# A change to a kernel

A Trainium2 kernel in raw Bass. Each change is traced through the code before it is run; then its result is given, and at the end why.

## The inputs

The reference program's inputs, by name, type and shape:

~~~text
x: float32 [64, 64, 256]
ctx_512: float32 [64, 64, 64]
L0_xattn_q_norm_w: float32 [256]
L0_xattn_k_norm_w: float32 [64]
L0_xattn_w_out: float32 [256, 256]
L0_ffn_input_ids: int32 [4, 128]
L0_ffn_gate_w: float32 [16, 256]
L0_ffn_gate_b: float32 [16]
L0_ffn_W1: float32 [16, 176, 256]
L0_ffn_W3: float32 [16, 176, 256]
L0_ffn_W2: float32 [16, 256, 176]
L0_ffn_Ws1: float32 [176, 256]
L0_ffn_Ws3: float32 [176, 256]
L0_ffn_Ws2: float32 [256, 176]
~~~

## The kernel

This version passes the check below. Parts that the changes do not touch are left out, as marked.

~~~python
import concourse.bass as bass
from concourse import mybir
from contextlib import ExitStack
RC = {"desc": 0, "tri": 16, "ia": 144, "ib": 160, "rev": 168, "tile": 200, "pos": 232, "blk": 240, "sel": 248}
def xattn_moe_kernel(
    nc: bass.Bass,
    x: bass.AP,
    ctx: bass.AP,
    wq_norm: bass.AP,
    wk_norm: bass.AP,
    w_out: bass.AP,
    gate_w: bass.AP,
    gate_b: bass.AP,
    w13: bass.AP,
    w2: bass.AP,
    ws13: bass.AP,
    ws2: bass.AP,
    const_rope: bass.AP,
    const_attn: bass.AP,
    const_pick: bass.AP,
    const_route: bass.AP,
    out: bass.AP,
):
    f32, bf16, i32 = mybir.dt.float32, mybir.dt.bfloat16, mybir.dt.int32
    ALU = mybir.AluOpType
    ACT = mybir.ActivationFunctionType
    AX = mybir.AxisListType
    P = 128
    TOK, D = x.shape
    TILES = TOK // P
    S = 64
    G, NH, NL, HD = 4, 2, 2, 16
    KV = G * HD
    E = gate_b.shape[-1]
    CAP = 128
    I2 = w13.shape[-1]
    I = I2 // 2
    IA, IB = 112, I - 112
    LN_EPS = 1e-5
    RMS_EPS = 1e-5
    FAR = 8192.0
    BLOCKS = TOK // 512
    LATE = 3
    WRING = 4
    with ExitStack() as ctx_all:
        def keep(stack, name, shape, dt):
            return stack.enter_context(nc.sbuf_tensor(name, shape, dt))
        def sem(name):
            return ctx_all.enter_context(nc.semaphore(name))
        z_rows = nc.dram_tensor("z_rows", [TOK, D], f32).ap()
        X = keep(ctx_all, "X", [P, TILES, D], f32)
        ZT = keep(ctx_all, "ZT", [P, 2, TOK], f32)
        ident = keep(ctx_all, "ident", [P, P], f32)
        GW = keep(ctx_all, "GW", [P, 2, 32], f32)
        WS13 = keep(ctx_all, "WS13", [P, 2, I2], f32)
        WS2 = keep(ctx_all, "WS2", [P, 2, D], f32)
        rc = keep(ctx_all, "rc", [P, const_route.shape[1]], f32)
        at = ExitStack()
        C = keep(at, "C", [P, TILES, KV], f32)
        ropec = keep(at, "ropec", [P, 2, P], f32)
        ropet = keep(at, "ropet", [P, 2, 3, P], f32)
        XH = keep(at, "XH", [P, 2, 2, D], f32)
        KH = keep(at, "KH", [P, 2, 2, P], f32)
        rp = keep(at, "rp", [P, 2, 3 * P], f32)
        QKT = keep(at, "QKT", [P, 2, 3, P], f32)
        KBD = keep(at, "KBD", [P, 2, 2, G * S], f32)
        wqn = keep(at, "wqn", [P, 2, NL], f32)
        wkn = keep(at, "wkn", [P, 2], f32)
        kmask = keep(at, "kmask", [P, G], f32)
        attc = keep(at, "attc", [P, const_attn.shape[1]], f32)
        pickf = keep(at, "pickf", [80, const_pick.shape[1]], f32)
        identb = keep(at, "identb", [P, P], bf16)
        pick = keep(at, "pick", [80, 8, P], bf16)
        WO = keep(at, "WO", [P, NL, D], f32)
        stats = keep(at, "stats", [P, 2, 3, 6], f32)
# ... lines 76 to 83 left out
        QA = keep(at, "QA", [P, 2, NH, 2, P], bf16)
        KA = keep(at, "KA", [P, 2, 2, G * S], bf16)
        MX = keep(at, "MX", [P, 2, 16], bf16)
        MM = keep(at, "MM", [80, 2, P], bf16)
        PT = keep(at, "PT", [P, 2, NH, 2, 2, P], f32)
        VBD = keep(at, "VBD", [P, 2, 2, 2, 2, HD], f32)
        logsum = keep(at, "logsum", [P, 2 * P], f32)
        rsum = keep(at, "rsum", [P, 2 * P], f32)
        OT = keep(at, "OT", [P, 2, NL, 2, S], f32)
        Z = keep(at, "Z", [P, 2, D], f32)
        at.close()
        ff = ctx_all.enter_context(ExitStack())
        GA = keep(ff, "GA", [P, 2, 2, 512], f32)
        UA = keep(ff, "UA", [P, 2, 2, 512], f32)
        H = keep(ff, "H", [P, 2, 2, 512], f32)
        DS = keep(ff, "DS", [P, 2, 512], f32)
        OUTB = keep(ff, "OUTB", [P, 2, 2, 512], f32)
        LS = keep(ff, "LS", [P, 2, 512], f32)
        W13 = keep(ff, "W13", [P, WRING, 2, I2], f32)
        W2 = keep(ff, "W2", [P, WRING, 2, D], f32)
        XG = keep(ff, "XG", [P, WRING, D], f32)
        GB = keep(ff, "GB", [P, E], f32)
        RW = [keep(ff, f"RW{i}", [P, TILES * E], f32) for i in range(7)]
        RS = [keep(ff, f"RS{i}", [P, TILES], f32) for i in range(4)]
        MB = keep(ff, "MB", [P, TILES * E], bf16)
# ... lines 109 to 113 left out
        HT = TILES // 4
        HN = HT * 2
        NV = 5
        OA = keep(ff, "OA", [P, 2, HN, 16, 8], bf16)
        OBE = keep(ff, "OBE", [P, HN, 8, 8], bf16)
        OBV = keep(ff, "OBV", [P, 2, HN, NV, 64], bf16)
# ... lines 120 to 130 left out
        XE = keep(ff, "XE", [P, 2, 2, P], f32)
        SE = keep(ff, "SE", [P, 2, 2, P], f32)
        HE = keep(ff, "HE", [P, 2, 2, P], f32)
        YE = keep(ff, "YE", [P, WRING, D], f32)
        PS = ctx_all.enter_context(nc.psum_tensor("PS", [P, 8, 512], f32))
        B = [PS[:, i, :] for i in range(8)]
        plain_ps, swap_ps, max_ps, sc_ps, pv_ps, mix_ps = B[0], B[1], (B[2], B[3]), (B[4], B[5]), B[6], B[7]
        mixb = mix_ps[:, 256:320].bitcast(bf16)
        x_in = [sem(f"x_in{i}") for i in range(4)]
        rope_in, attc_in, wout_in, ws_in, rc_in = (sem(n) for n in ("rope_in", "attc_in", "wout_in", "ws_in", "rc_in"))
        v_in = [sem(f"v_in{i}") for i in range(2)]
        zero_done, setup_pool = sem("zero_done"), sem("setup_pool")
        const_b, tables = sem("const_b"), sem("tables")
        stats_done, aggr_done, var_done = sem("stats_done"), sem("aggr_done"), sem("var_done")
        veps_done = sem("veps_done")
        rstd_done, xhat_done, khat_done = sem("rstd_done"), sem("xhat_done"), sem("khat_done")
        shift_done, swap_done = sem("shift_done"), sem("swap_done")
        qk_transposed, roped, qkt_done = sem("qk_transposed"), sem("roped"), sem("qkt_done")
        kbd_done = [sem(f"kbd_done{b}") for b in range(2)]
# ... lines 150 to 155 left out
        def after(eng, s, n):
            if not isinstance(n, int) or n > 0:
                eng.wait_ge(s, n)
        FIRST, LOOP0, LOOP1, LAST = -2, 8, 30, TILES + 7
        DRAIN = TILES + 1
        X_CHUNKS = [(0, 1), (1, 4), (4, 8), (8, TILES)]
        def pipeline(eng, body):
            for t in range(FIRST, LOOP0):
                body(t, t % 2, t // 2)
            with eng.Fori(0, (LOOP1 - LOOP0) // 2) as i:
                for p in range(2):
                    body(i * 2 + (LOOP0 + p), p, i + LOOP0 // 2)
            for t in range(LOOP1, LAST):
                body(t, t % 2, t // 2)
        def active(t, lag):
            return not isinstance(t, int) or 0 <= t - lag < TILES
        def x_loaded(eng, t, lag):
            if isinstance(t, int):
                for c, (lo, _) in enumerate(X_CHUNKS):
                    if t - lag == lo:
                        eng.wait_ge(x_in[c], 32)
        def key_blocks(eng, u, q, b):
            eng.wait_ge(qkt_done, u + 1)
            after(eng, scored, u - 1)
            after(eng, ka_done, u - 1)
            eng.tensor_tensor(KBD[:, q, b, :].rearrange("p (g k) -> p g k", g=G),
                              QKT[:, q, NL, b * S:(b + 1) * S].unsqueeze(1).to_broadcast([P, G, S]),
                              kmask[:, :].unsqueeze(2).to_broadcast([P, G, S]), ALU.mult).then_inc(kbd_done[b], 1)
        xe_ps, ge_ps, ye_bank = (B[6], B[7]), (B[5], B[0]), (B[1], B[2])
        block = ctx_all.enter_context(nc.Block())
        lg_done, ls_done, lt_done, l_done = sem("lg_done"), sem("ls_done"), sem("lt_done"), sem("l_done")
        rt = sem("rt")
        exp_done, ln_done, sqrt_done = sem("exp_done"), sem("ln_done"), sem("sqrt_done")
        mask_done, prefix_done, cnt_done = sem("mask_done"), sem("prefix_done"), sem("cnt_done")
# ... lines 190 to 203 left out
        def _(sp):
            x_v = x.rearrange("(n p) c -> p n c", p=P)
            c_v = ctx.rearrange("(n p) c -> p n c", p=P)
            def load_x(c):
                lo, hi = X_CHUNKS[c]
                sp.dma_start(C[:, lo:hi, :], c_v[:, lo:hi, :]).then_inc(x_in[c], 16)
                sp.dma_start(X[:, lo:hi, :], x_v[:, lo:hi, :]).then_inc(x_in[c], 16)
            load_x(0)
            sp.dma_start(ident[:, :], const_rope[:, 0:P]).then_inc(rope_in, 16)
            sp.dma_start(ropec[:, :, :], const_rope[:, P:3 * P].rearrange("p (a b) -> p a b", a=2)).then_inc(rope_in, 16)
            sp.dma_start(kmask[:, :], const_rope[:, 3 * P:3 * P + G]).then_inc(rope_in, 16)
            sp.dma_start(wqn[:, :, :], wq_norm).then_inc(rope_in, 16)
            sp.dma_start(wkn[:, :], wk_norm).then_inc(rope_in, 16)
            load_x(1)
            sp.dma_start(attc[:, :], const_attn).then_inc(attc_in, 16)
            sp.dma_start(pickf[:, :], const_pick).then_inc(attc_in, 16)
            load_x(2)
            sp.dma_start(WO[:, :, :], w_out).then_inc(wout_in, 16)
            load_x(3)
            sp.dma_start(rc[:, :], const_route).then_inc(rc_in, 16)
            sp.dma_start(WS13[:, :, :], ws13).then_inc(ws_in, 16)
            sp.dma_start(WS2[0:IA, 0, :], ws2[0:IA, :]).then_inc(ws_in, 16)
            sp.dma_start(WS2[0:IB, 1, :], ws2[IA:I, :]).then_inc(ws_in, 16)
            sp.dma_start(GW[:, :, 0:E], gate_w).then_inc(ws_in, 16)
            def body(t, p, i2):
                if active(t, 2):
                    u, q = t - 2, p
                    if isinstance(t, int) and t == 2:
                        sp.wait_ge(zero_done, 1)
                    after(sp, pv_done, u - 1)
                    for g2 in range(2):
                        for b in range(2):
                            sp.dma_start(VBD[g2 * S:(g2 + 1) * S, q, b, :, g2, :],
                                         ctx_v[u * 2 + b, :, :, g2, :]).then_inc(v_in[q], 16)
                if active(t, 6):
                    u, q = t - 6, p
                    sp.wait_ge(z_done, u + 1)
                    sp.dma_start(z_rows[bass.ds(u * P, P), :] if not isinstance(u, int) else z_rows[u * P:(u + 1) * P, :],
                                 Z[:, q, :]).then_inc(z_stored[q], 16)
# ... lines 243 to 245 left out
            sp.wait_ge(z_stored[1], 16 * (TILES // 2))
            sp.dma_start(GB[:, :], gate_b.to_broadcast([P, E])).then_inc(rc_in, 16)
            def load_w(e, r):
                sp.dma_start(W13[:, r, :, :], w13[e, :, :, :]).then_inc(w_in[r], 16)
                sp.dma_start(W2[0:IA, r, 0, :], w2[e, 0:IA, :]).then_inc(w_in[r], 16)
                sp.dma_start(W2[0:IB, r, 1, :], w2[e, IA:I, :]).then_inc(w_in[r], 16)
            for e in range(WRING):
                load_w(e, e)
            out_v = out.rearrange("(n j p) c -> n p j c", j=2, p=P)
            def store_res(n, k, slot, stored):
                sp.dma_start(out_v[n * 2 + k, :, :, :], OUTB[:, slot, k, :].rearrange("p (j c) -> p j c", j=2)).then_inc(stored, 16)
# ... lines 257 to 269 left out
        def _(pool):
# ... lines 271 to 275 left out
            def body(t, p, i2):
                if active(t, 1):
                    key_blocks(pool, t - 1, (p + 1) % 2, 1)
                if active(t, -1):
                    u, q = t + 1, (p + 1) % 2
                    pool.wait_ge(xhat_done, u + 1)
                    after(pool, qk_transposed, u - 1)
                    xs = XH[:, q, 0, :].rearrange("p (n h d) -> p n h d", h=2, d=8)
                    hs = XH[:, q, 1, :].rearrange("p (n h d) -> p n h d", h=2, d=8)
                    for h in range(2):
                        pool.tensor_tensor(hs[:, :, 1 - h, :], xs[:, :, h, :], zero[:, :].unsqueeze(1).to_broadcast([P, 16, 8]), ALU.add).then_inc(swap_done, 1)
                lo = 0 if active(t, -2) else 2
                hi = 3 if active(t, 6) else 2
                if lo < hi:
                    q = (p + 1) % 2
                    if lo == 0:
                        pool.wait_ge(var_done, (t + 3) * 3)
                    if hi == 3:
                        pool.wait_ge(z_var, (t - 5) * 2)
                    after(pool, z_done, t - 7)
                    pool.tensor_tensor(rstd[:, q, lo:hi], var_in[:, q, lo:hi], neghalf[:, lo:hi], ALU.pow).then_inc(rstd_done, 1)
                    pool.wait_ge(rstd_done, t + 3)
                    pool.tensor_tensor(shift[:, q, lo:hi], negmean[:, q, lo:hi], rstd[:, q, lo:hi], ALU.mult).then_inc(shift_done, 1)
                if active(t, 0):
                    u, q = t, p
                    pool.wait_ge(roped, (u + 1) * 2)
                    after(pool, scored, u - 1)
                    after(pool, qa_done, (u - 1) * 2)
                    after(pool, kbd_done[0], u - 1)
                    pool.tensor_tensor(QKT[:, q, :, :].rearrange("p a b -> p (a b)"), rp[:, 0, :], rp[:, 1, :], ALU.add).then_inc(qkt_done, 1)
            def block_h(m, q):
                pool.wait_ge(silu_done, m * 4 + 4)
                after(pool, dn_done, m - 1)
                pool.tensor_tensor(H[0:IA, q, 0, :], GA[0:IA, q, 0, :], UA[0:IA, q, 0, :], ALU.mult).then_inc(h_done, 1)
                pool.tensor_tensor(H[0:IB, q, 1, :], GA[0:IB, q, 1, :], UA[0:IB, q, 1, :], ALU.mult).then_inc(h_done, 1)
            def block_res(m, first):
                for k in range(2):
                    pool.wait_ge(dn_copied, m * 2 + (k + 1))
                    if not first:
                        pool.wait_ge(res_stored[k], m * 16)
                    pool.tensor_tensor(OUTB[:, 0, k, :].rearrange("p (j c) -> p j c", j=2),
                                       DS[:, k, :].rearrange("p (j c) -> p j c", j=2),
                                       X[:, bass.ds(m * 4 + 2 * k, 2), :] if not isinstance(m, int) else X[:, m * 4 + 2 * k:m * 4 + 2 * k + 2, :],
                                       ALU.add).then_inc(res_done, 1)
            def body_and_ffn(t, p, i2):
                body(t, p, i2)
                if isinstance(t, int) and t == DRAIN + 4:
                    pool.wait_ge(scored, TILES)
                    block_h(0, 0)
# ... lines 325 to 332 left out
            def gather(e):
                if e >= WRING:
                    pool.wait_ge(xe_t, e - WRING + 1)
                pool.indirect_dma_start(out=XG[:, e % WRING, :], out_offset=None, in_=z_rows,
                                        in_offset=bass.IndirectOffsetOnAxis(ap=idx[:, e:e + 1], axis=0)).then_inc(xg_in[e % WRING], 16)
            block_h(BLOCKS - 2, 0)
            pool.wait_ge(lists_done, 2)
# ... lines 340 to 349 left out
            for e in range(E):
# ... lines 351 to 355 left out
                pool.indirect_dma_start(out=out, out_offset=bass.IndirectOffsetOnAxis(ap=idx[:, e:e + 1], axis=0),
                                        in_=YE[:, e % WRING, :], in_offset=None, compute_op=ALU.add).then_inc(added, 16)
            pool.wait_ge(added, 16 * E)
        @block.scalar
        def _(act):
            nc.scalar.preload_act_table_set("natural_log_exp_and_others")
            def constants():
                act.wait_ge(rope_in, 80)
                act.activation(identb[:, :], ident[:, :], ACT.Copy).then_inc(const_b, 1)
                act.wait_ge(attc_in, 32)
                act.activation(pick[:, :, :].rearrange("p a b -> p (a b)"), pickf[:, :], ACT.Copy).then_inc(const_b, 1)
                for q in range(2):
                    for b in range(2):
                        act.activation(KA[S:P, q, b, :], attc[S:P, 0:256], ACT.Copy).then_inc(const_b, 1)
                        for nh in range(NH):
                            act.activation(QA[S:P, q, nh, b, :], attc[S:P, 256:384], ACT.Copy).then_inc(const_b, 1)
                    act.activation(MM[0:S, q, :], attc[0:S, 384:512], ACT.Copy).then_inc(const_b, 1)
            def body(t, p, i2):
                if active(t, -1):
                    u, q = t + 1, (p + 1) % 2
                    act.wait_ge(shift_done, t + 2)
                    after(act, qk_transposed, u - 1)
                    after(act, swap_done, (u - 1) * 2)
                    act.activation(XH[:, q, 0, :], X[:, u, :], ACT.Identity, bias=shift[:, p, 0:1], scale=rstd[:, p, 0:1]).then_inc(xhat_done, 1)
                if isinstance(t, int) and t == 0:
                    constants()
                if active(t, 2):
                    u, q = t - 2, p
                    act.wait_ge(max_transposed, u + 1)
                    after(act, scored, u - 1)
                    act.activation(MM[S:S + 16, q, :], mixb[0:16, :], ACT.Copy, scale=-1.0).then_inc(mm_done, 1)
                if active(t, 7):
                    u = t - 7
                    act.wait_ge(z_transposed, u + 1)
                    zt = ZT[:, :, bass.ds(u * P, P)] if not isinstance(u, int) else ZT[:, :, u * P:(u + 1) * P]
                    act.activation(zt, mix_ps[:, 0:2 * P].rearrange("p (a b) -> p a b", a=2), ACT.Copy).then_inc(zt_done, 1)
                if active(t, 1):
                    u, q = t - 1, (p + 1) % 2
                    for b in range(2):
                        act.wait_ge(kbd_done[b], u + 1)
                    after(act, max_scored, u - 1)
                    act.activation(KA[0:S, q, :, :], KBD[0:S, q, :, :], ACT.Copy).then_inc(ka_done, 1)
                if active(t, 6):
                    u, q = t - 6, p
                    act.wait_ge(shift_done, t + 3)
                    after(act, z_transposed, u - 1)
                    if not isinstance(u, int):
                        act.wait_ge(z_stored[q], (i2 - 3) * 16)
                    elif u >= 2:
                        act.wait_ge(z_stored[q], 16 * (u // 2))
                    act.activation(Z[:, q, :], X[:, u, :], ACT.Identity, bias=shift[:, 1 - q, 2:3], scale=rstd[:, 1 - q, 2:3]).then_inc(z_done, 1)
                if active(t, 2):
                    u, q = t - 2, p
                    act.wait_ge(scored, u + 1)
                    after(act, pv_done, u - 1)
                    act.activation(PT[:, q, :, :, :, :].rearrange("p n a b c -> p (n a b c)"),
                                   PS[:, 4:6, :].rearrange("p n c -> p (n c)"), ACT.Exp).then_inc(probs_done, 1)
                if active(t, 0):
                    u, q = t, p
                    act.wait_ge(qkt_done, u + 1)
                    after(act, max_scored, u - 1)
                    for nh in range(NH):
                        act.activation(QA[0:S, q, nh, :, :].rearrange("p b (nl s) -> p b nl s", nl=NL),
                                       QKT[nh * S:(nh + 1) * S, q, 0:NL, :].rearrange("p nl (b s) -> p b nl s", b=2),
                                       ACT.Copy).then_inc(qa_done, 1)
                if active(t, 3):
                    u = t - 3
                    act.wait_ge(pv_done, u + 1)
                    act.activation(logsum[:, :], pv_ps[:, 2 * P:4 * P], ACT.Ln).then_inc(log_done, 1)
                    act.wait_ge(log_done, u + 1)
                    after(act, ot_done, u)
                    act.activation(rsum[:, :], logsum[:, :], ACT.Exp, scale=-1.0).then_inc(rsum_done, 1)
            def block_silu(m, q, bank=0):
                act.wait_ge(gu_done, m * 3 + 3)
                after(act, h_done, (m - 1) * 2)
                act.activation(GA[0:IA, q, 0, :], B[bank][0:IA, :], ACT.Silu).then_inc(silu_done, 1)
                act.activation(UA[0:IA, q, 0, :], B[bank + 1][0:IA, :], ACT.Copy).then_inc(silu_done, 1)
                act.activation(GA[0:IB, q, 1, :], B[bank + 2][0:IB, :], ACT.Silu).then_inc(silu_done, 1)
                act.activation(UA[0:IB, q, 1, :], B[bank + 2][IB:2 * IB, :], ACT.Copy).then_inc(silu_done, 1)
            def block_dn(m):
                act.wait_ge(dn_done, m + 1)
                after(act, res_done, m * 2)
                for k in range(2):
                    act.activation(DS[:, k, :], B[3 + k][:, :], ACT.Copy).then_inc(dn_copied, 1)
            def body_and_ffn(t, p, i2):
                body(t, p, i2)
                if isinstance(t, int) and t == DRAIN + 1:
                    nc.scalar.preload_act_table_set("silu_and_others")
                elif isinstance(t, int) and t == DRAIN + 3:
                    act.wait_ge(roped, TILES * 2)
                    block_silu(0, 0)
# ... lines 447 to 463 left out
                    q = r % 2
                    act.wait_ge(ge_done, n * WRING + (r + 1))
                    act.activation(SE[0:IA, q, 0, :], ge_ps[q][0:IA, 0:P], ACT.Silu).then_inc(se_done, 1)
                    act.activation(SE[0:IB, q, 1, :], ge_ps[q][0:IB, 2 * P:3 * P], ACT.Silu).then_inc(se_done, 1)
        @block.tensor
        def _(pe):
            pe.wait_ge(rope_in, 80)
            def body(t, p, i2):
                if active(t, 0):
                    u, q = t, p
                    pe.wait_ge(swap_done, (u + 1) * 2)
                    pe.wait_ge(khat_done, (u + 1) * 3)
                    after(pe, roped, u * 2)
# ... lines 477 to 480 left out
                    last.then_inc(qk_transposed, 1)
                def score(nh):
                    u, q = t - 2, p
                    rows = slice(nh * S, (nh + 1) * S)
                    for b in range(2):
                        for gp in range(2):
                            col = (b * 2 + gp) * P
                            pe.matmul(sc_ps[nh][:, col:col + P], KBD[rows, q, b, gp * P:(gp + 1) * P],
                                      QKT[rows, q, 0:NL, b * S:(b + 1) * S], start=(b == 0 and gp == 0), stop=False,
                                      skip_group_check=True)
# ... lines 491 to 498 left out
                    for c in range(2):
                        last = pe.transpose(mix_ps[:, c * P:(c + 1) * P], Z[:, q, c * P:(c + 1) * P], ident[:, :])
                    last.then_inc(z_transposed, 1)
                if active(t, 2):
                    u, q = t - 2, p
                    pe.wait_ge(max_done, u + 1)
                    pe.transpose(mixb[0:16, 0:P], MX[:, q, :], identb[:, :]).then_inc(max_transposed, 1)
                if active(t, 2):
                    score(1)
                    pe.wait_ge(mm_done, t - 1)
                    for nh in range(NH):
                        for b in range(2):
                            for gp in range(2):
                                col = (b * 2 + gp) * P
                                last = pe.matmul(sc_ps[nh][:, col:col + P], pick[:, (nh * 2 + b) * 2 + gp, :], MM[:, p, :],
                                                 start=False, stop=True, skip_group_check=True)
                    last.then_inc(scored, 1)
                if active(t, 1):
                    u, q = t - 1, (p + 1) % 2
                    if isinstance(t, int) and u == 0:
                        pe.wait_ge(const_b, 16)
                    pe.wait_ge(ka_done, u + 1)
                    pe.wait_ge(qa_done, (u + 1) * 2)
                    after(pe, max_done, u)
                    for nh in range(NH):
                        for b in range(2):
                            last = pe.matmul(max_ps[nh][:, b * 256:(b + 1) * 256], QA[:, q, nh, b, :], KA[:, q, b, :],
# ... lines 526 to 545 left out
                if active(t, 4):
                    u, q = t - 4, p
                    if isinstance(t, int) and u == 0:
                        pe.wait_ge(wout_in, 16)
                    pe.wait_ge(ot_done, u + 1)
                    if active(t, 2):
# ... lines 552 to 560 left out
            GU = ((0, IA), (IA, 2 * IA), (2 * IA, I2))
            def gu_part(m, k, bank):
                cols = slice(m * 512, (m + 1) * 512)
                lo, hi = GU[k]
                for c in range(2):
                    last = pe.matmul(B[bank][0:hi - lo, :], WS13[:, c, lo:hi], ZT[:, c, cols], start=(c == 0), stop=(c == 1))
                last.then_inc(gu_done, 1)
            def body_and_ffn(t, p, i2):
                if isinstance(t, int) and t >= DRAIN:
                    part = t - DRAIN
                    if part == 0:
                        pe.wait_ge(ws_in, 64)
                        pe.wait_ge(zt_done, 8)
                        pe.wait_ge(roped, TILES * 2)
# ... lines 575 to 596 left out
            def block_gu(m):
                pe.wait_ge(silu_done, 4 if m == 2 else m * 4)
                for k in range(3):
                    gu_part(m, k, k)
            def block_down(m, q):
                pe.wait_ge(h_done, m * 2 + 2)
                if m > BLOCKS - LATE:
                    pe.wait_ge(late_res_done, (m - (BLOCKS - LATE)) * 2)
                else:
                    after(pe, dn_copied, m * 2)
                for j in range(4):
                    o = B[3 + j // 2][:, (j % 2) * D:(j % 2 + 1) * D]
                    pe.matmul(o, H[0:IA, q, 0, j * P:(j + 1) * P], WS2[0:IA, 0, :], start=True, stop=False)
                    last = pe.matmul(o, H[0:IB, q, 1, j * P:(j + 1) * P], WS2[0:IB, 1, :], start=False, stop=True)
                last.then_inc(dn_done, 1)
            def prefix():
                pe.wait_ge(mask_done, 3)
                pe.matmul(B[5][:, :], trib[:, :], MB[:, :], start=True, stop=False, skip_group_check=True)
                for i in range(TILES - 1):
                    later = B[5][:, (i + 1) * E:TILES * E].rearrange("p (n e) -> p n e", e=E)
                    rep = MB[:, i * E:(i + 1) * E].unsqueeze(1).to_broadcast([P, TILES - 1 - i, E])
                    pe.matmul(later, onesb[:, :], rep, start=False, stop=(i == TILES - 2), skip_group_check=True)
                pe.matmul(B[6][:, :], onesb[:, :], MB[:, :], start=True, stop=True).then_inc(prefix_done, 1)
            def dispatch(c):
                pe.wait_ge(hot_done, c + 1)
                for i in range(HT):
                    for h, bank in ((0, B[7]), (1, B[5])):
                        last = pe.matmul(bank[:, 0:NV * 64], OA[:, c % 2, i * 2 + h, :, :].rearrange("p a e -> p (a e)"),
                                         OBV[:, c % 2, i * 2 + h, :, :].rearrange("p v b -> p (v b)"),
                                         start=(c == 0 and i == 0), stop=(c == 3 and i == HT - 1), skip_group_check=True)
                last.then_inc(dispatched, 1)
            def lists():
                pe.wait_ge(lay_done, 1)
                for hv in range(4):
                    h, v = hv // 2, hv % 2
                    last = pe.matmul(B[6][:, v * E + h * 8:v * E + h * 8 + 8], lay[:, hv, :, :].rearrange("p b a -> p (b a)"),
                                     rc[:, RC["blk"]:RC["blk"] + 8], start=True, stop=True)
                last.then_inc(listed, 1)
# ... lines 635 to 654 left out
            def expert_t(n, r):
                q = r % 2
                pe.wait_ge(xg_in[r], n * 16 + 16)
                e = n * WRING + r
                after(pe, xe_done, e - 1)
                for c in range(2):
                    last = pe.transpose(xe_ps[q][:, c * P:(c + 1) * P], XG[:, r, c * P:(c + 1) * P], ident[:, :])
                last.then_inc(xe_t, 1)
            def expert_gu(n, r):
                q = r % 2
                e = n * WRING + r
                pe.wait_ge(w_in[r], n * 48 + 48)
                pe.wait_ge(xe_done, e + 1)
                after(pe, he_done, (e - 1) * 2)
                for k, (lo, hi) in enumerate(((0, IA), (IA, 2 * IA), (2 * IA, I2))):
                    for c in range(2):
                        last = pe.matmul(ge_ps[q][0:hi - lo, k * P:(k + 1) * P], W13[:, r, c, lo:hi], XE[:, q, c, :],
                                         start=(c == 0), stop=(c == 1))
                last.then_inc(ge_done, 1)
            def expert_down(n, r):
                q = r % 2
                e = n * WRING + r
                pe.wait_ge(he_done, e * 2 + 2)
                after(pe, ye_done, e - 1)
                pe.matmul(ye_bank[q][:, 0:D], HE[0:IA, q, 0, :], W2[0:IA, r, 0, :], start=True, stop=False)
                pe.matmul(ye_bank[q][:, 0:D], HE[0:IB, q, 1, :], W2[0:IB, r, 1, :], start=False, stop=True).then_inc(ye_ps, 1)
            def experts(n):
                for r in range(WRING):
                    if r < WRING - 1:
                        expert_t(n, r + 1)
                    else:
                        expert_t(n + 1, 0) if not (isinstance(n, int) and n == E // WRING - 1) else None
                    if isinstance(n, int) and n == 0 and r < 2:
                        expert_gu(0, 1) if r else expert_down(0, 0)
                        continue
                    expert_gu(n, r)
                    if r > 0:
                        expert_down(n, r - 1)
                    elif not (isinstance(n, int) and n == 0):
                        expert_down(n - 1, WRING - 1)
# ... lines 695 to 699 left out
            with pe.Fori(1, E // WRING - 1) as n:
                experts(n)
            experts(E // WRING - 1)
            expert_down(E // WRING - 1, WRING - 1)
        @block.vector
        def _(dve):
            dve.memset(negmean[:, :, :], 0.0).then_inc(tables, 1)
            dve.wait_ge(tables, 1)
            def rope_tables():
                dve.wait_ge(rope_in, 80)
                for v in range(2):
                    for nl in range(NL):
                        dve.tensor_scalar(ropet[:, v, nl, :], ropec[:, v, :], wqn[:, v, nl:nl + 1], HD ** -0.5, ALU.mult, ALU.mult).then_inc(tables, 1)
                    dve.tensor_scalar(ropet[:, v, NL, :], ropec[:, v, :], wkn[:, v:v + 1], None, ALU.mult).then_inc(tables, 1)
                dve.wait_ge(tables, 7)
            def body(t, p, i2):
                rolled = not isinstance(t, int)
                q = (p + 1) % 2
                def stats_ready():
                    if active(t, -2):
                        dve.wait_ge(stats_done, (t + 3) * 2)
                    if active(t, 6):
                        dve.wait_ge(z_stats, t - 5)
# ... lines 723 to 741 left out
                if active(t, 4):
# ... lines 743 to 747 left out
                    dve.tensor_tensor(OT[:, p, :, :, :].rearrange("p nl b s -> p b nl s"),
                                      pv_ps[:, 0:2 * P].rearrange("p (b nl s) -> p b nl s", b=2, nl=NL),
                                      rsum[:, :].rearrange("p (b nl s) -> p b nl s", b=2, nl=NL), ALU.mult).then_inc(ot_done, 1)
                if active(t, -2):
                    dve.wait_ge(aggr_done, (t + 3) * 2)
                    after(dve, shift_done, t + 1)
                    dve.tensor_scalar(veps[:, q:q + 1], mv[:, q, 1, 1:2], RMS_EPS, None, ALU.add).then_inc(veps_done, 1)
                    dve.tensor_scalar(var_in[:, q, 0:1], mv[:, q, 0, 1:2], 1.0 + RMS_EPS, LN_EPS * RMS_EPS, ALU.mult, ALU.add).then_inc(var_done, 1)
                    dve.tensor_scalar(negmean[:, q, 0:1], mv[:, q, 0, 0:1], -1.0, None, ALU.mult).then_inc(var_done, 1)
                if active(t, 6):
                    dve.wait_ge(z_aggr, t - 5)
                    after(dve, shift_done, t + 1)
                    dve.tensor_scalar(var_in[:, q, 2:3], mv[:, q, 2, 1:2], LN_EPS, None, ALU.add).then_inc(z_var, 1)
                    dve.tensor_scalar(negmean[:, q, 2:3], mv[:, q, 2, 0:1], -1.0, None, ALU.mult).then_inc(z_var, 1)
                if active(t, -2):
                    dve.wait_ge(veps_done, t + 3)
# ... lines 764 to 771 left out
                if active(t, 0):
# ... lines 773 to 775 left out
                    for v, bank in ((0, plain_ps), (1, swap_ps)):
                        dve.tensor_tensor(rp[:, v, :], bank[:, 0:3 * P], ropet[:, v, :, :].rearrange("p a b -> p (a b)"), ALU.mult).then_inc(roped, 1)
                if active(t, -1):
                    u, q = t + 1, (p + 1) % 2
                    dve.wait_ge(rstd_done, u + 1)
                    cv = C[:, u, :].unsqueeze(1).to_broadcast([P, 2, KV])
                    dve.tensor_scalar(KH[:, q, 0, :].rearrange("p (a c) -> p a c", a=2), cv, rstd[:, p, 1:2], None, ALU.mult).then_inc(khat_done, 1)
                    cs = C[:, u, :].rearrange("p (g h d) -> p g h d", h=2, d=8)
                    ks = KH[:, q, 1, :].rearrange("p (a g h d) -> p a g h d", a=2, h=2, d=8)
                    for h in range(2):
                        dve.tensor_scalar(ks[:, :, :, 1 - h, :], cs[:, :, h, :].unsqueeze(1).to_broadcast([P, 2, G, 8]),
                                          rstd[:, p, 1:2], None, ALU.mult).then_inc(khat_done, 1)
                if active(t, 1):
                    u, q = t - 1, (p + 1) % 2
# ... lines 790 to 793 left out
            N = TILES * E
            step = [0]
            def link(ins):
                step[0] += 1
                ins.then_inc(rt, 1)
                dve.wait_ge(rt, step[0])
            def rcc(name, n):
                return rc[:, RC[name]:RC[name] + n]
            def te(ap):
                return ap.rearrange("p (n e) -> p n e", e=E)
            def per_tile(ap):
                return ap.unsqueeze(2).to_broadcast([P, TILES, E])
            def per_expert(ap):
                return ap.unsqueeze(1).to_broadcast([P, TILES, E])
# ... lines 808 to 810 left out
            L = RW[0]
# ... lines 812 to 815 left out
            dve.wait_ge(l_done, 2)
            dve.wait_ge(rc_in, 32)
            link(dve.scalar_tensor_tensor(out=RW[1][:, :], in0=L[:, :], scalar=-1.0, in1=L[:, :], op0=ALU.mult, op1=ALU.min))
            ex, lg, sr = RW[2], RW[3], RW[4]
# ... lines 820 to 840 left out
            M = RW[3]
# ... lines 842 to 874 left out
            def quarter(t, c, n):
                return t[:, c * HN * 8:(c + 1) * HN * 8].rearrange("p (n e) -> p n e", e=8).unsqueeze(2).to_broadcast([P, HN, n, 8])
            for c in range(4):
# ... lines 878 to 886 left out
                dve.tensor_scalar(OBV[:, c % 2, :, 4, :], OBE[:, :, :, :].rearrange("p n b e -> p n (b e)"),
                                  rcc("pos", 1), None, ALU.mult).then_inc(hot_done, 1)
                dve.wait_ge(hot_done, c + 1)
            dve.wait_ge(dispatched, 4)
# ... lines 891 to 899 left out
            dve.tensor_tensor(lay[:, :, :, :].rearrange("p v b a -> p (v b) a"),
                              dr[:, :, :].rearrange("p v b -> p (v b)").unsqueeze(2).to_broadcast([P, 32, 16]),
                              rcc("sel", 16).unsqueeze(1).to_broadcast([P, 32, 16]), ALU.mult).then_inc(lay_done, 1)
            dve.wait_ge(listed, 1)
            dve.tensor_copy(idx[:, :], B[6][:, 0:E]).then_inc(lists_done, 1)
            dve.tensor_copy(wslot[:, :], B[6][:, E:2 * E]).then_inc(lists_done, 1)
            dve.wait_ge(lists_done, 2)
            def late_res(n):
                m = BLOCKS - LATE + n
                dve.wait_ge(dn_done, m + 1)
                if n == 1:
                    for k in range(2):
                        dve.wait_ge(res_stored[k], (BLOCKS - LATE) * 16)
                elif n >= 2:
                    dve.wait_ge(late_stored[n - 2], 32)
                for k in range(2):
                    dve.tensor_tensor(OUTB[:, (n + 1) % 2, k, :].rearrange("p (j c) -> p j c", j=2),
                                      B[3 + k][:, :].rearrange("p (j c) -> p j c", j=2),
                                      X[:, m * 4 + 2 * k:m * 4 + 2 * k + 2, :], ALU.add).then_inc(late_res_done, 1)
            def xe(e, r):
                q = r % 2
                dve.wait_ge(xe_t, e + 1)
                after(dve, ge_done, e - 1)
                dve.tensor_copy(XE[:, q, :, :].rearrange("p a b -> p (a b)"), xe_ps[q][:, 0:2 * P]).then_inc(xe_done, 1)
            def he(e, r):
                q = r % 2
                dve.wait_ge(se_done, e * 2 + 2)
                after(dve, ye_ps, e - 1)
                dve.tensor_tensor(HE[0:IA, q, 0, :], ge_ps[q][0:IA, P:2 * P], SE[0:IA, q, 0, :], ALU.mult).then_inc(he_done, 1)
                dve.tensor_tensor(HE[0:IB, q, 1, :], ge_ps[q][IB:2 * IB, 2 * P:3 * P], SE[0:IB, q, 1, :], ALU.mult).then_inc(he_done, 1)
            def ye(e, r):
                q = r % 2
                dve.wait_ge(ye_ps, e + 1)
                after(dve, added, (e - WRING + 1) * 16)
                dve.tensor_scalar(YE[:, r, :], ye_bank[q][:, 0:D], wslot[:, bass.ds(e, 1)] if not isinstance(e, int) else wslot[:, e:e + 1], None, ALU.mult).then_inc(ye_done, 1)
            def experts(n, first=False, last=False):
                for r in range(WRING):
                    e = n * WRING + r
                    if not (last and r == WRING - 1):
                        xe(e + 1, (r + 1) % WRING)
                    if first and r == 0:
                        ye(0, 0)
                    else:
                        he(e, r)
                    if not (first and r < 2):
                        ye(e - 1, (r - 1) % WRING)
# ... lines 946 to 949 left out
            late_res(2)
            experts(0, first=True)
            with dve.Fori(1, E // WRING - 1) as n:
                experts(n)
            experts(E // WRING - 1, last=True)
            ye(E - 1, WRING - 1)
_INS = ["x", "ctx", "wq_norm", "wk_norm", "w_out", "gate_w", "gate_b", "w13", "w2", "ws13", "ws2",
        "const_rope", "const_attn", "const_pick", "const_route"]
def _constants(np):
    p = np.arange(128)
    pos = np.arange(64)
    inv = (np.float32(1.0) / np.float32(10000.0) ** (np.arange(0, 16, 2, dtype=np.float32) / np.float32(16))).astype(np.float32)
    ang = np.outer(inv[p % 8], np.tile(pos, 2).astype(np.float32)).astype(np.float32)
    sign = np.where(p % 16 < 8, -1.0, 1.0)[:, None]
    kmask = (p[:, None] % 64 // 16 == np.arange(4)[None, :])
    rope = np.concatenate([np.eye(128), np.cos(ang), np.sin(ang) * sign, kmask], 1)
    attn = np.zeros((128, 544))
    j = np.arange(64)[:, None]
    attn[64:, 0:256] = np.tile(np.where(pos[None, :] > j, -1e30, 0.0), (1, 4))
    attn[64:, 256:384] = np.tile(np.eye(64), (1, 2))
    attn[:64, 384:512] = np.tile(np.where(j > pos[None, :], -1e30, 0.0), (1, 2))
    attn[:, 512:544] = p[:, None] // 64 == np.arange(32)[None, :] // 16
    pick = np.zeros((80, 8, 2, 64))
    pick[:64] = np.eye(64)[:, None, None, :]
    for blk in range(8):
        nb, gp = blk // 2, blk % 2
        for g2 in range(2):
            pick[64 + nb * 4 + gp * 2 + g2, blk, g2, :] = 1.0
    route = np.zeros((128, 264))
    tok = np.arange(32)[None, :] * 128 + p[:, None]
    route[:, RC["desc"]:RC["desc"] + 16] = 16 - np.arange(16)
    route[:, RC["tri"]:RC["tri"] + 128] = p[:, None] < p[None, :]
    route[:, RC["ia"]:RC["ia"] + 16] = np.arange(16)
    route[:, RC["ib"]:RC["ib"] + 8] = np.arange(8)
    route[:, RC["rev"]:RC["rev"] + 32] = 127 - tok
    route[:, RC["tile"]:RC["tile"] + 32] = np.arange(32)
    route[:, RC["pos"]] = p
    route[:, RC["blk"]:RC["blk"] + 8] = p[:, None] % 8 == np.arange(8)[None, :]
    route[:, RC["sel"]:RC["sel"] + 16] = p[:, None] // 8 == np.arange(16)[None, :]
    return {"const_rope": rope, "const_attn": attn, "const_pick": pick.reshape(80, 1024), "const_route": route}
def kernel(**inputs):
# ... lines 991 to 994 left out
    order = np.arange(256).reshape(4, 2, 2, 16).transpose(2, 1, 0, 3).reshape(-1)
    swap = order.reshape(-1, 2, 8)[:, ::-1].reshape(-1)
    kv = np.arange(64)
    kvswap = kv.reshape(-1, 2, 8)[:, ::-1].reshape(-1)
    def rows(w):
        return w[order].reshape(2, 128, -1).transpose(1, 0, 2)
    def gate_up(w1, w3):
        return rows(np.concatenate([w1[:112], w3[:112], w1[112:], w3[112:]], 0).T)
    wq, wk = a["L0_xattn_q_norm_w"], a["L0_xattn_k_norm_w"]
    arrays = {
        "x": a["x"].reshape(4096, 256)[:, order],
        "ctx": a["ctx_512"].reshape(4096, 64),
        "wq_norm": np.stack([wq[order].reshape(2, 128), wq[swap].reshape(2, 128)]).transpose(2, 0, 1),
        "wk_norm": np.stack([np.tile(wk[kv], 2), np.tile(wk[kvswap], 2)], 1),
        "w_out": rows(a["L0_xattn_w_out"].T[:, order]),
        "gate_w": rows(a["L0_ffn_gate_w"].T),
        "gate_b": a["L0_ffn_gate_b"].reshape(1, 16),
        "w13": np.stack([gate_up(a["L0_ffn_W1"][e], a["L0_ffn_W3"][e]) for e in range(16)]),
        "w2": a["L0_ffn_W2"].transpose(0, 2, 1)[:, :, order],
        "ws13": gate_up(a["L0_ffn_Ws1"], a["L0_ffn_Ws3"]),
# ... lines 1015 to 1019 left out
    for name in _INS:
        v = np.ascontiguousarray(arrays[name])
        feed[name] = v
        args.append(nc.dram_tensor(name, v.shape, mybir.dt.from_np(v.dtype), kind="ExternalInput").ap())
    args.append(nc.dram_tensor("out", (4096, 256), mybir.dt.float32, kind="ExternalOutput").ap())
# ... lines 1025 to 1029 left out
~~~

## The check

Each version is built for the chip and then run in the instruction-level simulator with its race detector on. The run must end, and the outputs must be finite and agree with the reference within bounds. A version can fail by a data race, a semaphore race, a deadlock, NaN or inf, wrong values, a read of memory that it has not written, or a refusal by the build. The simulator fills memory that was never written with NaN and refuses most reads of bytes that still belong to an earlier tile. The race detector takes semaphore waits and drains, with what follows from them, as order. Queue order serves between TensorE's matmuls and transposes, except in the row-tile case below; on another engine it does not order a compute instruction's write after an earlier compute instruction's read, whatever the distance. It also counts as data races, when nothing orders them, two engines on one PSUM bank and 32-partition quadrant, reads included; two matmuls from different row tiles of one tiling mode into one bank and quadrant; and two Pool instructions in which different Q7 cores both read or both write the same 16 partitions, the cores being counted from each operand's start partition. A wait on an engine's compute instruction covers its earlier compute instructions. Most reads of SBUF or PSUM bytes last written under another tensor's name are refused, padding included.

## Change 1, to the kernel above

~~~diff
--- before.py
+++ after.py
@@ -6,8 +6,7 @@
     nc: bass.Bass,
     x: bass.AP,
     ctx: bass.AP,
-    wq_norm: bass.AP,
-    wk_norm: bass.AP,
+    qk_norm: bass.AP,
     w_out: bass.AP,
     gate_w: bass.AP,
     gate_b: bass.AP,
@@ -40,6 +39,7 @@
     RMS_EPS = 1e-5
     FAR = 8192.0
     BLOCKS = TOK // 512
+    WARM = 7
     LATE = 3
     WRING = 4
     with ExitStack() as ctx_all:
@@ -57,16 +57,14 @@
         rc = keep(ctx_all, "rc", [P, const_route.shape[1]], f32)
         at = ExitStack()
         C = keep(at, "C", [P, TILES, KV], f32)
-        ropec = keep(at, "ropec", [P, 2, P], f32)
+        ropec = keep(at, "ropec", [P, 2 * P + G], f32)
         ropet = keep(at, "ropet", [P, 2, 3, P], f32)
         XH = keep(at, "XH", [P, 2, 2, D], f32)
         KH = keep(at, "KH", [P, 2, 2, P], f32)
         rp = keep(at, "rp", [P, 2, 3 * P], f32)
         QKT = keep(at, "QKT", [P, 2, 3, P], f32)
         KBD = keep(at, "KBD", [P, 2, 2, G * S], f32)
-        wqn = keep(at, "wqn", [P, 2, NL], f32)
-        wkn = keep(at, "wkn", [P, 2], f32)
-        kmask = keep(at, "kmask", [P, G], f32)
+        qkn = keep(at, "qkn", [P, 2, NL + 1], f32)
         attc = keep(at, "attc", [P, const_attn.shape[1]], f32)
         pickf = keep(at, "pickf", [80, const_pick.shape[1]], f32)
         identb = keep(at, "identb", [P, P], bf16)
@@ -137,10 +135,10 @@
         plain_ps, swap_ps, max_ps, sc_ps, pv_ps, mix_ps = B[0], B[1], (B[2], B[3]), (B[4], B[5]), B[6], B[7]
         mixb = mix_ps[:, 256:320].bitcast(bf16)
         x_in = [sem(f"x_in{i}") for i in range(4)]
-        rope_in, attc_in, wout_in, ws_in, rc_in = (sem(n) for n in ("rope_in", "attc_in", "wout_in", "ws_in", "rc_in"))
+        ident_in, rope_in, attc_in, wout_in, ws_in, rc_in = (sem(n) for n in ("ident_in", "rope_in", "attc_in", "wout_in", "ws_in", "rc_in"))
         v_in = [sem(f"v_in{i}") for i in range(2)]
         zero_done, setup_pool = sem("zero_done"), sem("setup_pool")
-        const_b, tables = sem("const_b"), sem("tables")
+        const_b, tables, warm_in = sem("const_b"), sem("tables"), sem("warm_in")
         stats_done, aggr_done, var_done = sem("stats_done"), sem("aggr_done"), sem("var_done")
         veps_done = sem("veps_done")
         rstd_done, xhat_done, khat_done = sem("rstd_done"), sem("xhat_done"), sem("khat_done")
@@ -180,7 +178,7 @@
             after(eng, ka_done, u - 1)
             eng.tensor_tensor(KBD[:, q, b, :].rearrange("p (g k) -> p g k", g=G),
                               QKT[:, q, NL, b * S:(b + 1) * S].unsqueeze(1).to_broadcast([P, G, S]),
-                              kmask[:, :].unsqueeze(2).to_broadcast([P, G, S]), ALU.mult).then_inc(kbd_done[b], 1)
+                              ropec[:, 2 * P:2 * P + G].unsqueeze(2).to_broadcast([P, G, S]), ALU.mult).then_inc(kbd_done[b], 1)
         xe_ps, ge_ps, ye_bank = (B[6], B[7]), (B[5], B[0]), (B[1], B[2])
         block = ctx_all.enter_context(nc.Block())
         lg_done, ls_done, lt_done, l_done = sem("lg_done"), sem("ls_done"), sem("lt_done"), sem("l_done")
@@ -209,12 +207,10 @@
                 sp.dma_start(C[:, lo:hi, :], c_v[:, lo:hi, :]).then_inc(x_in[c], 16)
                 sp.dma_start(X[:, lo:hi, :], x_v[:, lo:hi, :]).then_inc(x_in[c], 16)
             load_x(0)
-            sp.dma_start(ident[:, :], const_rope[:, 0:P]).then_inc(rope_in, 16)
-            sp.dma_start(ropec[:, :, :], const_rope[:, P:3 * P].rearrange("p (a b) -> p a b", a=2)).then_inc(rope_in, 16)
-            sp.dma_start(kmask[:, :], const_rope[:, 3 * P:3 * P + G]).then_inc(rope_in, 16)
-            sp.dma_start(wqn[:, :, :], wq_norm).then_inc(rope_in, 16)
-            sp.dma_start(wkn[:, :], wk_norm).then_inc(rope_in, 16)
+            sp.dma_start(ident[:, :], const_rope[:, 0:P]).then_inc(ident_in, 16)
             load_x(1)
+            sp.dma_start(ropec[:, :], const_rope[:, P:3 * P + G]).then_inc(rope_in, 16)
+            sp.dma_start(qkn[:, :, :], qk_norm).then_inc(rope_in, 16)
             sp.dma_start(attc[:, :], const_attn).then_inc(attc_in, 16)
             sp.dma_start(pickf[:, :], const_pick).then_inc(attc_in, 16)
             load_x(2)
@@ -360,16 +356,16 @@
         def _(act):
             nc.scalar.preload_act_table_set("natural_log_exp_and_others")
             def constants():
-                act.wait_ge(rope_in, 80)
+                act.wait_ge(attc_in, 32)
+                act.activation(KA[S:P, :, :, :].rearrange("p q b c -> p (q b) c"), attc[S:P, 0:256].unsqueeze(1).to_broadcast([S, 4, 256]),
+                               ACT.Copy).then_inc(const_b, 1)
+                act.activation(QA[S:P, :, :, :, :].rearrange("p q n b c -> p (q n b) c"), attc[S:P, 256:384].unsqueeze(1).to_broadcast([S, 8, P]),
+                               ACT.Copy).then_inc(const_b, 1)
+                act.activation(MM[0:S, :, :], attc[0:S, 384:512].unsqueeze(1).to_broadcast([S, 2, P]), ACT.Copy).then_inc(const_b, 1)
+            def more_constants():
+                act.wait_ge(ident_in, 16)
                 act.activation(identb[:, :], ident[:, :], ACT.Copy).then_inc(const_b, 1)
-                act.wait_ge(attc_in, 32)
                 act.activation(pick[:, :, :].rearrange("p a b -> p (a b)"), pickf[:, :], ACT.Copy).then_inc(const_b, 1)
-                for q in range(2):
-                    for b in range(2):
-                        act.activation(KA[S:P, q, b, :], attc[S:P, 0:256], ACT.Copy).then_inc(const_b, 1)
-                        for nh in range(NH):
-                            act.activation(QA[S:P, q, nh, b, :], attc[S:P, 256:384], ACT.Copy).then_inc(const_b, 1)
-                    act.activation(MM[0:S, q, :], attc[0:S, 384:512], ACT.Copy).then_inc(const_b, 1)
             def body(t, p, i2):
                 if active(t, -1):
                     u, q = t + 1, (p + 1) % 2
@@ -379,6 +375,8 @@
                     act.activation(XH[:, q, 0, :], X[:, u, :], ACT.Identity, bias=shift[:, p, 0:1], scale=rstd[:, p, 0:1]).then_inc(xhat_done, 1)
                 if isinstance(t, int) and t == 0:
                     constants()
+                if isinstance(t, int) and t == 1:
+                    more_constants()
                 if active(t, 2):
                     u, q = t - 2, p
                     act.wait_ge(max_transposed, u + 1)
@@ -467,7 +465,11 @@
                     act.activation(SE[0:IB, q, 1, :], ge_ps[q][0:IB, 2 * P:3 * P], ACT.Silu).then_inc(se_done, 1)
         @block.tensor
         def _(pe):
-            pe.wait_ge(rope_in, 80)
+            pe.wait_ge(warm_in, 1)
+            zeros = PT[:, 0, 0, 0, :, :].rearrange("p a b -> p (a b)")
+            for _ in range(WARM):
+                pe.matmul(pv_ps[:, 0:2 * P], zeros[:, 0:P], zeros, start=True, stop=True)
+            pe.wait_ge(ident_in, 16)
             def body(t, p, i2):
                 if active(t, 0):
                     u, q = t, p
@@ -502,6 +504,8 @@
                 if active(t, 2):
                     u, q = t - 2, p
                     pe.wait_ge(max_done, u + 1)
+                    if isinstance(t, int) and u == 0:
+                        pe.wait_ge(const_b, 5)
                     pe.transpose(mixb[0:16, 0:P], MX[:, q, :], identb[:, :]).then_inc(max_transposed, 1)
                 if active(t, 2):
                     score(1)
@@ -516,7 +520,7 @@
                 if active(t, 1):
                     u, q = t - 1, (p + 1) % 2
                     if isinstance(t, int) and u == 0:
-                        pe.wait_ge(const_b, 16)
+                        pe.wait_ge(const_b, 3)
                     pe.wait_ge(ka_done, u + 1)
                     pe.wait_ge(qa_done, (u + 1) * 2)
                     after(pe, max_done, u)
@@ -703,14 +707,15 @@
             expert_down(E // WRING - 1, WRING - 1)
         @block.vector
         def _(dve):
+            dve.memset(PT[:, 0, 0, 0, :, :], 0.0).then_inc(warm_in, 1)
             dve.memset(negmean[:, :, :], 0.0).then_inc(tables, 1)
             dve.wait_ge(tables, 1)
             def rope_tables():
-                dve.wait_ge(rope_in, 80)
+                dve.wait_ge(rope_in, 32)
                 for v in range(2):
                     for nl in range(NL):
-                        dve.tensor_scalar(ropet[:, v, nl, :], ropec[:, v, :], wqn[:, v, nl:nl + 1], HD ** -0.5, ALU.mult, ALU.mult).then_inc(tables, 1)
-                    dve.tensor_scalar(ropet[:, v, NL, :], ropec[:, v, :], wkn[:, v:v + 1], None, ALU.mult).then_inc(tables, 1)
+                        dve.tensor_scalar(ropet[:, v, nl, :], ropec[:, v * P:(v + 1) * P], qkn[:, v, nl:nl + 1], HD ** -0.5, ALU.mult, ALU.mult).then_inc(tables, 1)
+                    dve.tensor_scalar(ropet[:, v, NL, :], ropec[:, v * P:(v + 1) * P], qkn[:, v, NL:NL + 1], None, ALU.mult).then_inc(tables, 1)
                 dve.wait_ge(tables, 7)
             def body(t, p, i2):
                 rolled = not isinstance(t, int)
@@ -953,7 +958,7 @@
                 experts(n)
             experts(E // WRING - 1, last=True)
             ye(E - 1, WRING - 1)
-_INS = ["x", "ctx", "wq_norm", "wk_norm", "w_out", "gate_w", "gate_b", "w13", "w2", "ws13", "ws2",
+_INS = ["x", "ctx", "qk_norm", "w_out", "gate_w", "gate_b", "w13", "w2", "ws13", "ws2",
         "const_rope", "const_attn", "const_pick", "const_route"]
 def _constants(np):
     p = np.arange(128)
@@ -1004,8 +1009,8 @@
     arrays = {
         "x": a["x"].reshape(4096, 256)[:, order],
         "ctx": a["ctx_512"].reshape(4096, 64),
-        "wq_norm": np.stack([wq[order].reshape(2, 128), wq[swap].reshape(2, 128)]).transpose(2, 0, 1),
-        "wk_norm": np.stack([np.tile(wk[kv], 2), np.tile(wk[kvswap], 2)], 1),
+        "qk_norm": np.concatenate([np.stack([wq[order].reshape(2, 128), wq[swap].reshape(2, 128)]).transpose(2, 0, 1),
+                                   np.stack([np.tile(wk[kv], 2), np.tile(wk[kvswap], 2)], 1)[:, :, None]], 2),
         "w_out": rows(a["L0_xattn_w_out"].T[:, order]),
         "gate_w": rows(a["L0_ffn_gate_w"].T),
         "gate_b": a["L0_ffn_gate_b"].reshape(1, 16),
~~~

### Trace

1. The diff, hunk by hunk:
 - Signature: `wq_norm` and `wk_norm` become `qk_norm`. `WARM = 7` is new.
 - SBUF: `ropec` grows from 256 to 260 columns, and `qkn [P,2,3]` replaces `wqn`, `wkn` and `kmask`.
 - Semaphores: `ident_in` and `warm_in` are added.
 - `key_blocks` reads `ropec[:, 2*P:2*P+G]`.
 - Sync loads: `ident` goes alone on `ident_in`. `ropec` and `qkn` follow `load_x(1)` on `rope_in`.
 - Scalar: 16 constant copies become 3 at t=0 and 2 at t=1, with `rope_in` no longer waited on.
 - Tensor: 7 warm matmuls go into bank 6. Waits become `ident_in` 16, `const_b` 3 and `const_b` 5.
 - Vector: a memset of part of `PT` is added, and `rope_tables` waits for 32.
 - Host: `_INS` and the arrays change.

2. Host and load shapes. `const_rope` has 128+128+128+4 = 388 columns, so `P:3*P+G` is 128:388, 260 columns, matching `ropec`. The wq stack is (2,2,128), transposed to (128,2,2). The wk stack (128,2) with a new axis is (128,2,1). The concat on axis 2 gives (128,2,3), which is `qkn`. Column NL=2 holds wk and columns 0,1 hold wq. `ropec[:, v*P:(v+1)*P]` picks cos for v=0 and sin for v=1, as before. `_INS` order equals the signature order: x, ctx, qk_norm, w_out. The values agree.

3. `rope_in` counts. There are two DMAs of 16, so 32 is the total, and `dve.wait_ge(rope_in, 32)` waits for all of it. `tables` gets 1 plus 2*(2+1) = 7, matching the wait for 7. The `PT` memset increments `warm_in`, not `tables`, so it does not disturb that count.

4. Does Pool read the mask columns before they land? Pool's `key_blocks` waits `qkt_done` u+1. The QKT add waits `roped` (u+1)*2. The `roped` products read `ropet`, which Vector builds only after `rope_in` 32. For u=0 the chain is rope_in 32, tables, roped 2, qkt_done 1, key block. Vector's own half follows its own wait. The call to `rope_tables` is among the left-out body lines, yet the product cannot be right without it. That read is ordered.

5. `const_b` counts. In the old code, with NH=2, each q gave 2*(1+2)+1 = 7, twice 7 plus 2 = 16, which agrees with the old wait. The new count is 3 in `constants` and 2 in `more_constants`, total 5. At t=1, u=0, Tensor waits 3: KA, QA and MM constants are written for both q. The max matmul reads only QA and KA. At t=2, u=0, it waits 5 before the transpose with `identb`, and the `pick` matmuls come later in the same body. All five come from one engine. Can the waits deadlock? Scalar reaches `more_constants` at t=1 after `ident_in` and `attc_in` only, before anything needing `max_transposed`. No cycle forms.

6. Shapes of the broadcast copies. `KA[S:P]` is [64,2,2,256], viewed as [64,4,256]; the source is [64,256] broadcast to [S,4,256]. `QA[S:P]` is [64,2,2,2,128], viewed as [64,8,128] against [S,8,P]. `MM[0:S]` is [64,2,128] against [S,2,P]. These are SBUF operands with at most three dimensions, starting at partition 64 or 0. `pickf` arrives on `attc_in`, fully waited on in `constants` one trip earlier on the same engine.

7. The removed Scalar wait on `rope_in` 80 covered only `ident` among Scalar's direct reads. `ident_in` 16 now stands before the `identb` copy. Tensor's direct rope input is also only `ident`, and KBD reaches it through `ka_done`. Any Tensor read of `attc` columns 512:544 is in left-out lines. If it comes after `max_scored`, `const_b` 3 still implies `attc_in` 32.

8. Warm matmuls. `PT[:, 0, 0, 0, :, :]` is [P,2,128], so `zeros` is 256 columns. The stationary operand is 128 columns, the output is 256 fp32 columns in bank 6, within one bank. Vector memsets all the bytes, and Tensor waits `warm_in` 1. Does Scalar's first Exp into `PT` race with the memset or the matmul reads? It waits `scored` 1, incremented by a Tensor instruction after all seven matmuls, and these follow the memset. Both hazards are ordered. Bank 6 is next written by the real pv matmuls on Tensor, and its readers wait `pv_done`. The warm group sets `has_written` bits in columns 0:256. The Trainium skill's PSUM page says a start matmul clears a whole bank's bits on the 32-partition quadrants that it writes. The pv flags are left out, but reuse of the bank by later tiles meets set bits as well.

9. Memory overlay. `at.close()` puts the `ff` tensors over the attention ones. GA (8192 B) lies on C (8192). UA (8192) lay exactly on ropec 1024 + ropet 3072 + XH 4096. H lay on KH 2048 + rp 3072 + QKT 3072, and DS on KBD 4096. Now ropec is 1040 B, so the following tensors move by 16 B if allocations are packed. The old small sum is 1024+16+8+16 = 1064 and the new one is 1040+24 = 1064, so from `attc` on nothing moves if allocations are packed. Allocator padding is not shown.

10. Mask under UA. The mask sat under OUTB and now sits at bytes 1024:1040 of `UA[:,0]`. Scalar writes `UA[0:IA, 0, 0, :]` (first 2048 B) and `UA[0:IB, 0, 1, :]` in `block_silu(0,0)` at t = DRAIN+3 = 36, after `roped` 64. `roped` alone does not cover the last `key_blocks` (u=31, t=32), which follows it. But Scalar's body at t=32 waits `kbd_done[b]` 32 for both b. Those increments are on the mask-reading instructions of Vector and Pool. The overwrite is ordered.

11. The other shifted edges:
 - The last bytes of XH are under H q=0. Pool's `block_h(0,0)` waits `scored` 32, after Tensor's last XH transposes.
 - QKT's last bytes are under DS. `block_dn` waits `dn_done`, which follows `h_done` and so `scored` 32. The QKT readers on Pool and Vector end at `kbd_done` 32, already waited on.
 - KBD's last bytes are under OUTB. `block_res` comes after `scored` 32 and `ka_done` 32, which Tensor takes before its last max score.
 - ropet's last bytes move to UA q=1, written even later.

12. Weighing. No wait has a wrong count, and each new operand has a writer before its first read. The riskiest new access is UA's write over the mask columns, closed by `act.wait_ge(kbd_done[b], u + 1)` at u=31. Next is the PT memset, closed by `act.wait_ge(scored, u + 1)`. What remains is the unseen lines and any allocation padding. The forecast is a pass.

Verdict before the run: it passes the check (chance of passing: 87 in 100).

### Result

The version passed the check.

## Why change 1 passed

A near version failed with a semaphore race:

~~~text
SemaphoreRace: Activation (I-924) waits for semaphore $106 attc_in >= 16, which can be met by SP (I-59) (incremented it to 16) and also by SP (I-60) (incremented it to 32): on hardware the wait may pass after either.
~~~

From that version to this one:

~~~diff
--- before.py
+++ after.py
@@ -40,4 +40,5 @@
     FAR = 8192.0
     BLOCKS = TOK // 512
+    WARM = 7
     LATE = 3
     WRING = 4
@@ -138,5 +139,5 @@
         v_in = [sem(f"v_in{i}") for i in range(2)]
         zero_done, setup_pool = sem("zero_done"), sem("setup_pool")
-        const_b, tables = sem("const_b"), sem("tables")
+        const_b, tables, warm_in = sem("const_b"), sem("tables"), sem("warm_in")
         stats_done, aggr_done, var_done = sem("stats_done"), sem("aggr_done"), sem("var_done")
         veps_done = sem("veps_done")
@@ -356,5 +357,5 @@
             nc.scalar.preload_act_table_set("natural_log_exp_and_others")
             def constants():
-                act.wait_ge(attc_in, 16)
+                act.wait_ge(attc_in, 32)
                 act.activation(KA[S:P, :, :, :].rearrange("p q b c -> p (q b) c"), attc[S:P, 0:256].unsqueeze(1).to_broadcast([S, 4, 256]),
                                ACT.Copy).then_inc(const_b, 1)
@@ -365,5 +366,4 @@
                 act.wait_ge(ident_in, 16)
                 act.activation(identb[:, :], ident[:, :], ACT.Copy).then_inc(const_b, 1)
-                act.wait_ge(attc_in, 32)
                 act.activation(pick[:, :, :].rearrange("p a b -> p (a b)"), pickf[:, :], ACT.Copy).then_inc(const_b, 1)
             def body(t, p, i2):
@@ -466,4 +466,8 @@
         @block.tensor
         def _(pe):
+            pe.wait_ge(warm_in, 1)
+            zeros = PT[:, 0, 0, 0, :, :].rearrange("p a b -> p (a b)")
+            for _ in range(WARM):
+                pe.matmul(pv_ps[:, 0:2 * P], zeros[:, 0:P], zeros, start=True, stop=True)
             pe.wait_ge(ident_in, 16)
             def body(t, p, i2):
@@ -704,4 +708,5 @@
         @block.vector
         def _(dve):
+            dve.memset(PT[:, 0, 0, 0, :, :], 0.0).then_inc(warm_in, 1)
             dve.memset(negmean[:, :, :], 0.0).then_inc(tables, 1)
             dve.wait_ge(tables, 1)
~~~

The easiest place to break is the reordered constant setup on Scalar. `attc_in` is raised by two loads in flight, `attc` and then `pickf`, 16 each. The first new copy needs only `attc`, which invites `act.wait_ge(attc_in, 16)`.

The near version did exactly that and put `act.wait_ge(attc_in, 32)` before the `pick` copy. The message names that wait: it can be met by SP (I-59), which brought the count to 16, or SP (I-60), which brought it to 32. From the printed load order these are likely the `attc` and `pickf` DMAs.

Here `constants()` opens with `act.wait_ge(attc_in, 32)`, the total of both. That needs both full increments, and it also covers `pickf`, read one trip later by `more_constants()`. `rope_in` is treated alike (two loads, wait 32), and `ident_in` has a single load, so 16 is exact.

The deciding rule comes from the message. The Trainium skill's DMA page gives the chip's reason: with two DMAs sharing a semaphore, early engine completions of the later one can fill the count before the earlier data has landed. The near version also lacked the warm matmuls and the memset; its message does not bear on them.

The trace in hindsight. The forecast was right. Steps 3 and 5 to 8, with 10, carried it by counts and ordering chains. The rule the near version breaks was applied to `rope_in` in step 3; for `attc_in`, step 6 said only "fully waited on", without counting its two loads of 16.

Step 5 is false in "after `ident_in` and `attc_in` only": Scalar also passes `shift_done` 3 and, at t=0, `qkt_done` 1. No cycle follows, since `qkt_done` 1 rests on the first tile's transposes, before Tensor's `const_b` waits.

Step 4 inferred the unseen `rope_tables` call, step 8 the unseen pv matmuls, and step 9 assumed packed allocation. The pass shows no fault from these in the simulator, but it does not show that the allocation is packed.

Step 1 is wrong in one detail: `qkn` replaces only `wqn` and `wkn`, while the mask of `kmask` moves into the last four columns of `ropec`, as the step's own later line on `key_blocks` has it.

To carry over. When constant loads are regrouped or their waits moved, count every DMA that increments each semaphore; while both may be in flight, wait for the total of the shared semaphore, or give the load needed first its own, as `ident_in` does.
